# A change to a kernel

A Trainium2 kernel in Tile. Each change is traced through the code before it is run; then its result is given, and at the end why.

## The kernel

This version passes the check below. Parts that the changes do not touch are left out, as marked.

~~~python
from contextlib import ExitStack
import concourse.bass as bass
import concourse.tile as tile
from concourse import mybir
from concourse.masks import make_identity
from concourse._compat import with_exitstack
F32 = mybir.dt.float32
BF16 = mybir.dt.bfloat16
AF = mybir.ActivationFunctionType
ALU = mybir.AluOpType
PSUM = bass.MemoryType.PSUM
P = 128
GC = 2
GT = GC * P
D = 512
KD = D // P
E = 1024
KE = E // P
FF = 2048
KF = FF // P
TAPS = 4
HIST = TAPS - 1
# ... lines 23 to 27 left out
class Mixer:
    def __init__(self, name, heads, state, c_at, mup_z, mup_conv, eps, norm_after_gate):
        self.name = name
        self.heads = heads
        self.head = E // heads
        self.state = state
        self.mup_z = mup_z
        self.mup_conv = mup_conv
        self.eps = eps
        self.norm_after_gate = norm_after_gate
        self.conv = E + 2 * state
        self.tiles = self.conv // P
        self.z0 = 0
        self.h0 = E
        self.bc0 = 2 * E
        self.dt0 = E + self.conv
        self.cols = self.dt0 + heads
        self.c_tile, self.c_part = c_at
MIX_A = Mixer("a", 16, 64, (KE, 64), 1.0, 1.0, 1e-6, True)
MIX_B = Mixer("b", 64, 128, (KE + 1, 0), 0.25, 0.5, 1e-5, False)
# ... lines 48 to 81 left out
    gate_b,
    out_gamma,
    out_beta,
    out,
):
    nc = tc.nc
    NB, S, _ = x.shape
    NCH = S // P
    NT = NB * NCH
    const = ctx.enter_context(tc.tile_pool(name="const", bufs=1))
    xp = ctx.enter_context(tc.tile_pool(name="xp", bufs=6, reuse_waits="tile"))
    dr = ctx.enter_context(tc.tile_pool(name="dr", bufs=1, space=bass.MemoryType.DRAM))
    wts = ctx.enter_context(tc.tile_pool(name="wts", bufs=1))
    x_rows = x.rearrange("b (c p) d -> (b c) p d", p=P)
    out_rows = out.rearrange("b (c p) d -> (b c) p d", p=P)
    streams = [[x_rows[i] for i in range(NT)]]
    for part in ("a", "fa", "b"):
        streams.append([dr.tile([P, D], F32, tag=f"x{part}{i}", name=f"x{part}{i}") for i in range(NT)])
    streams.append([out_rows[i] for i in range(NT)])
    def load_x(src, i, name):
        t = xp.tile([P, D], F32, tag="x", name=name)
        (nc.sync if i % 2 == 0 else nc.gpsimd).dma_start(t, src[i])
        return t
    def load_big(tag, shape, src, name, parts):
        t = wts.tile(shape, F32, tag=tag, name=name)
        v = src.rearrange("(k p) n -> p k n", p=P)
        for i, (k0, k1, n0, n1) in enumerate(parts):
            eng = nc.sync if i % 2 == 0 else nc.gpsimd
            eng.dma_start(t[:, k0:k1, n0:n1], v[:, k0:k1, n0:n1])
        return t
    first_x = [load_x(x_rows, i, f"x_first{i}") for i in range(GC)]
    ident = const.tile([P, P], F32, tag="ident", name="ident")
    make_identity(nc, ident)
    ones = const.tile([P, P], F32, tag="ones", name="ones")
    nc.vector.memset(ones, 1.0)
    le = const.tile([P, P], F32, tag="le", name="le")
    nc.gpsimd.affine_select(
        out=le, in_=ones, compare_op=ALU.is_ge, fill=0.0, base=0, pattern=[[1, P]], channel_multiplier=-1
    )
    gt = const.tile([P, P], F32, tag="gt", name="gt")
    nc.gpsimd.affine_select(
        out=gt, in_=ones, compare_op=ALU.is_gt, fill=0.0, base=0, pattern=[[-1, P]], channel_multiplier=1
    )
    later = const.tile([P, P], BF16, tag="later", name="later")
    nc.vector.tensor_scalar(later, le, 1.0, -MASKED, ALU.subtract, ALU.mult)
    ident16 = const.tile([P, P], BF16, tag="ident16", name="ident16")
    nc.vector.tensor_copy(ident16, ident)
    neg_half = const.tile([P, 1], F32, tag="neg_half", name="neg_half")
    nc.vector.memset(neg_half, -0.5)
    def rsqrt(v):
        nc.gpsimd.tensor_tensor(v, v, neg_half[: v.shape[0]], ALU.pow)
    def layer_stats(pool, src, eps, tag, name, bufs=None):
        n = src.shape[0]
        st = pool.tile([P, 6], F32, tag=f"st_{tag}", name=f"st_{name}")
        nc.vector.bn_stats(st[:n], src)
        mv = pool.tile([P, 2], F32, tag=f"mv_{tag}", name=f"mv_{name}", bufs=bufs)
        nc.vector.bn_aggr(mv[:n], st[:n])
        nc.vector.tensor_scalar_add(mv[:n, 1:2], mv[:n, 1:2], eps)
        rsqrt(mv[:n, 1:2])
        return mv[:n]
    def normalize(dst, src, mv):
        nc.vector.tensor_scalar(dst, src, mv[:, 0:1], mv[:, 1:2], ALU.subtract, ALU.mult)
    def mixer(m, in_w, conv_w, conv_b, dt_bias, A_log, Dv, norm_w, out_w, src, dst, first):
        NH, HD, N = m.heads, m.head, m.state
        HB = 4
        HT = P // HD
        HALF = NH // 2
        CT = max(HD, 32)
        CG = P // CT
        HC = CT // HD
# ... lines 152 to 158 stand in the diff
            sm = stack.enter_context(tc.tile_pool(name=f"sm_{m.name}", bufs=2, reuse_waits="tile"))
            p_mm = stack.enter_context(tc.tile_pool(name=f"mm_{m.name}", bufs=3, space=PSUM))
            p_seg = stack.enter_context(tc.tile_pool(name=f"seg_{m.name}", bufs=1, space=PSUM))
            p_y = stack.enter_context(tc.tile_pool(name=f"y_{m.name}", bufs=1, space=PSUM))
            dram = stack.enter_context(tc.tile_pool(name=f"cs_{m.name}", bufs=2, space=bass.MemoryType.DRAM))
            def mm(name):
                return p_mm.tile([P, 512], F32, tag="mm", name=name)
            cuts = [(m.bc0, m.cols), (m.h0, m.h0 + 512), (m.h0 + 512, m.bc0), (m.z0, 512), (512, m.h0)]
            w_in = load_big(
                "w1", [P, KD, m.cols], in_w, f"w_in_{m.name}", [(0, KD, n0, n1) for n0, n1 in cuts]
            )
            cw = wk.tile([P, m.tiles, TAPS], F32, tag="cw", name=f"cw_{m.name}")
            nc.sync.dma_start(cw, conv_w)
            cb = wk.tile([P, m.tiles], F32, tag="cb", name=f"cb_{m.name}")
            nc.sync.dma_start(cb, conv_b)
            nw = wk.tile([P, KE], F32, tag="nw", name=f"nw_{m.name}")
            nc.sync.dma_start(nw, norm_w)
            dtb = wk.tile([P, NH], F32, tag="dtb", name=f"dtb_{m.name}")
            nc.sync.dma_start(dtb, dt_bias.partition_broadcast(P))
            Ab = wk.tile([P, NH], F32, tag="Ab", name=f"Ab_{m.name}")
            nc.sync.dma_start(Ab, A_log.partition_broadcast(P))
            Dc = wk.tile([P, KE], F32, tag="Dc", name=f"Dc_{m.name}")
            d_heads = Dv.rearrange("(e h) -> h e", h=HT)
            for h in range(HT):
                nc.sync.dma_start(
                    Dc[h * HD : (h + 1) * HD, :], d_heads[h : h + 1, :].to_broadcast([HD, KE])
                )
            w_out = load_big("w2", [P, KE, D], out_w, f"w_out_{m.name}", [(0, KE, 0, D)])
            nc.vector.tensor_scalar_mul(cw, cw, 0.5 * m.mup_conv)
            nc.vector.tensor_scalar_mul(cb, cb, 0.5)
            nc.vector.tensor_scalar_min(Ab, Ab, A_LOG_MAX)
            nc.scalar.activation(Ab, Ab, AF.Exp)
            nc.vector.tensor_scalar_mul(Ab, Ab, -A_SCALE)
            for e in range(KE):
                nc.vector.tensor_scalar_mul(w_out[:, e, :], w_out[:, e, :], nw[:, e : e + 1])
            hdts = [
                wk.tile([P, NH // HC, HW, HD], F32, tag=f"hdt{i}", name=f"hdt_{m.name}_{i}") for i in range(2)
            ]
            if HC > 1:
                for t in hdts:
                    nc.gpsimd.memset(t, 0.0)
            eye = ident.rearrange("p (r w) -> p r w", w=32)
            flags = wk.tile([P, TS + HB + 1], F32, tag="flags", name=f"flags_{m.name}")
            for i, at in enumerate([slice(t, t + 17, 16) for t in [*range(TS), *range(4, 4 + HB)]] + [slice(8, 9)]):
                nc.vector.tensor_reduce(flags[:, i : i + 1], eye[:, :, at], mybir.AxisListType.XY, ALU.add)
            pick, heads4, row8 = flags[:, :TS], flags[:, TS : TS + HB], flags[:, TS + HB :]
            pasts, sums = [], []
            for i in range(2):
                past = wk.tile([P, TS, P], F32, tag=f"past{i}", name=f"past_{m.name}_{i}")
                nc.vector.tensor_scalar_mul(past, pick.unsqueeze(2).to_broadcast([P, TS, P]), -1.0)
                nc.vector.tensor_scalar(past[:, :, 64:], past[:, :, 64:], row8, None, ALU.add)
                upto = wk.tile([P, HB, P], F32, tag=f"upto{i}", name=f"upto_{m.name}_{i}")
                nc.vector.tensor_copy(upto, heads4.unsqueeze(2).to_broadcast([P, HB, P]))
                nc.vector.scalar_tensor_tensor(
                    upto[:, :, :64], row8.unsqueeze(1).to_broadcast([P, HB, 64]), MASKED, upto[:, :, :64], ALU.mult, ALU.add
# ... lines 214 to 239 stand in the diff
                    for k in range(KD):
                        nc.tensor.matmul(
                            pd[:, :NH],
                            xnT[:, k, HIST + c * P : HIST + (c + 1) * P],
                            w_in[:, k, m.dt0 : m.dt0 + NH],
                            start=(k == 0),
# ... lines 246 to 275 stand in the diff
                        pcs[: 2 * HP, c * P : (c + 1) * P],
                        parts[:, c, :, :].rearrange("p i h -> p (i h)"),
                        le,
# ... lines 279 to 332 stand in the diff
                            nc.tensor.matmul(
                                pz[:, q * GT : (q + 1) * GT],
                                w_in[:, k, m.z0 + e * P : m.z0 + (e + 1) * P],
                                xnT[:, k, HIST:],
# ... lines 337 to 361 stand in the diff
                    for q in range(4):
                        nc.tensor.transpose(tp[:, q * P : (q + 1) * P], hs[half * 2 + q // 2][:, q % 2, cols], ident)
                    n = slice(half * HALF // HC, (half + 1) * HALF // HC)
# ... lines 365 to 371 stand in the diff
                    )
                    for r in range(2 * half, 2 * half + 2):
                        nc.gpsimd.tensor_mul(
                            hs[r][:, :, cols],
# ... lines 376 to 408 stand in the diff
                        for q in range(2):
                            at = slice(64 * q, 64 * q + 64)
                            nc.tensor.matmul(
                                sg_ps[at, r, :, at],
                                ident16[at, at],
                                later[at, at].unsqueeze(1).to_broadcast([64, HB, 64]),
                                start=True,
                                stop=False,
                                skip_group_check=True,
                            )
                    for r in range(4):
                        rows = slice(32 * r, 32 * r + 24)
                        nc.tensor.matmul(
                            sg_ps[:, r], past[rows, t, :], upto[rows], start=False, stop=True, skip_group_check=True
                        )
                    Ls = []
# ... lines 425 to 480 stand in the diff
                        sr = sq[:, 2 * r : 2 * r + 2, :]
                        if not m.norm_after_gate:
                            nc.scalar.activation(sr, yh, AF.Square)
                        nc.gpsimd.tensor_mul(yh, yh, zs[half * 2 + r][:, :, cols])
# ... lines 485 to 505 stand in the diff
                        nc.tensor.matmul(pst[:N, :], Bt, hdr[:, hsl], start=True, stop=True)
                        if begin:
# ... lines 508 to 539 stand in the diff
        stack = ExitStack()
        with stack:
            wk = stack.enter_context(tc.tile_pool(name=f"wk_f{r}", bufs=1, reuse_waits="tile"))
            sm = stack.enter_context(tc.tile_pool(name=f"sm_f{r}", bufs=4, reuse_waits="tile"))
            p_tp = stack.enter_context(tc.tile_pool(name=f"tp_f{r}", bufs=2, space=PSUM))
            p_g = stack.enter_context(tc.tile_pool(name=f"g_f{r}", bufs=2, space=PSUM))
            p_t = stack.enter_context(tc.tile_pool(name=f"t_f{r}", bufs=2, space=PSUM))
            p_c = stack.enter_context(tc.tile_pool(name=f"c_f{r}", bufs=2, space=PSUM))
            def row(src, tag, parts=P):
                t = wk.tile([parts, D], F32, tag=tag, name=f"{tag}_{r}")
                nc.gpsimd.dma_start(t, src.partition_broadcast(parts))
                return t
            def col(src, tag, n):
                t = wk.tile([P, n], F32, tag=tag, name=f"{tag}_{r}")
                nc.sync.dma_start(t, src)
                return t
            gw = wk.tile([P, KD, D], F32, tag="gw", name=f"gw_{r}")
            nc.gpsimd.dma_start(gw, gate_w.rearrange("(k p) n -> p k n", p=P))
            gb = row(gate_b, "gb")
            ing, inb = col(in_gamma, "ing", KD), col(in_beta, "inb", KD)
            agb, d2b = row(agg_b, "agb", NB), row(d2_b, "d2b", NB)
            png, pnb = col(pn_gamma, "png", KD), col(pn_beta, "pnb", KD)
            d1b = col(d1_b, "d1b", KF)
            w_agg = wk.tile([P, KD, D], F32, tag="aggbc", name=f"agg_{r}")
            nc.sync.dma_start(w_agg, agg_w.rearrange("(k p) n -> p k n", p=P))
            w_d1 = load_big("w1", [P, KD, FF], d1_w, f"d1_{r}", [(0, KD, q * D, (q + 1) * D) for q in range(FF // D)])
            d2_rows = d2_w.rearrange("(s r) n -> s r n", s=2)
            w_d2 = [load_big("w2", [P, KF // 2, D], d2_rows[0], f"d2a_{r}", [(0, KE, 0, D)])]
            t = wk.tile([P, KF // 2, D], F32, tag="d2b_w", name=f"d2b_w_{r}")
            nc.gpsimd.dma_start(t, d2_rows[1].rearrange("(k p) n -> p k n", p=P))
            w_d2.append(t)
            gam, bet, bcb = row(out_gamma, "gam"), row(out_beta, "bet"), row(bc_b, "bcb")
            def spread(ap):
                return ap.unsqueeze(2).to_broadcast([P, ap.shape[1], NB])
            def zero_columns(tag, n):
                t = wk.tile([P, n, 32], F32, tag=tag, name=f"{tag}_{r}")
                nc.gpsimd.memset(t, 0.0)
                return t
            tnT = zero_columns("tnT", KD)
            hT = zero_columns("hT", KF)
            sums = wk.tile([P, NB], F32, tag="sums", name=f"sums_{r}")
            nc.vector.tensor_copy(sums, ident[:, 0:NB])
            for g in range(1, CG):
                nc.vector.tensor_add(sums, sums, ident[:, 32 * g : 32 * g + NB])
            def to_columns(src, n, name):
                tp = p_c.tile([P, 512], F32, tag="c", name=name)
                for k in range(n):
                    nc.tensor.transpose(
                        tp[:, k * NB : (k + 1) * NB], src[:, k * P : (k + 1) * P], ident[:NB, :NB]
                    )
                return tp[:, : n * NB].rearrange("p (k b) -> p k b", k=n)
            def bank(name):
                return p_t.tile([P, D], F32, tag="t", name=name)
            def split_project(src, weight, name):
                ps = bank(name)
                n = len(weight)
                for k in range(n // CG):
                    for g in range(CG):
# ... lines 598 to 605 left out
                rows = wk.tile([P, D], F32, tag="rows", name=f"rows_{name}", bufs=2)
                nc.scalar.copy(rows, ps)
                ps = bank(f"sum_{name}")
# ... lines 609 to 618 left out
            th = wk.tile([NB, D], F32, tag="thought", name=f"thought_{r}")
# ... lines 620 to 622 left out
            for s in range(4):
# ... lines 624 to 628 left out
                ps = bank(f"d1_ps_{tag}")
# ... lines 630 to 638 left out
                hr = wk.tile([P, D], F32, tag="rows", name=f"hr_{tag}", bufs=2)
                nc.scalar.copy(hr, ps)
                tp = p_c.tile([P, 512], F32, tag="c", name=f"tph_{tag}")
# ... lines 642 to 645 left out
                bias = d1b.rearrange("p (g k) -> p k g", g=CG).unsqueeze(3).to_broadcast([P, KD, CG, NB])
# ... lines 647 to 650 left out
                ps = split_project(hT, [w_d2[k // KE][:, k % KE, :] for k in range(KF)], f"d2_ps_{tag}")
                nc.vector.tensor_add(th, th, ps)
            gated = []
            for i in range(NT):
                tag = f"{r}_{i}"
                xi = load_x(src, i, f"x_f{tag}")
                mv = layer_stats(sm, xi, 1e-5, "g", f"g{tag}", bufs=NT)
                nb = sm.tile([P, 1], F32, tag="nb", name=f"nb_{tag}", bufs=NT)
                nc.vector.scalar_tensor_tensor(nb, mv[:, 0:1], -1.0, mv[:, 1:2], ALU.mult, ALU.mult)
                xn = wk.tile([P, D], F32, tag="xn", name=f"xn_f{tag}", bufs=3)
                nc.scalar.activation(xn, xi, AF.Identity, bias=nb, scale=mv[:, 1:2])
                tp = p_tp.tile([P, 512], F32, tag="tp", name=f"tpg_{tag}")
                for k in range(KD):
                    nc.tensor.transpose(tp[:, k * P : (k + 1) * P], xn[:, k * P : (k + 1) * P], ident)
                xnT = wk.tile([P, KD, P], F32, tag="xnT", name=f"xnT_f{tag}", bufs=2)
                nc.scalar.copy(xnT.rearrange("p k t -> p (k t)"), tp)
                ps = p_g.tile([P, 512], F32, tag="g", name=f"g_ps_{tag}")
# ... lines 668 to 679 left out
            for b in range(NB):
                rep = wk.tile([P, KD, P], F32, tag="xnT", name=f"rep_{r}_{b}", bufs=2)
                nc.vector.tensor_copy(rep, thT[:, :, b : b + 1].to_broadcast([P, KD, P]))
                ps = bank(f"bc_ps_{r}_{b}")
# ... lines 684 to 688 left out
            for i in range(NT):
                tag = f"{r}_{i}"
                sg, nb, mv = gated[i]
                xi = load_x(src, i, f"x_g{tag}")
                nc.vector.scalar_tensor_tensor(sg, sg, 1.0, hbc[i // NCH], ALU.add, ALU.mult)
                o = wk.tile([P, D], F32, tag="xn", name=f"o_{tag}", bufs=3)
# ... lines 695 to 745 left out
def kernel(**inputs):
# ... lines 747 to 751 left out
    for name, lay in _INS:
# ... lines 753 to 755 left out
        args.append(nc.dram_tensor(f"in_{name}", a.shape, mybir.dt.from_np(a.dtype), kind="ExternalInput").ap())
    shape = inputs[_A + "x"].shape
    args.append(nc.dram_tensor("out_0", shape, F32, kind="ExternalOutput").ap())
# ... lines 759 to 762 left out
~~~

## The check

Each version is built for the chip and then run in the instruction-level simulator with its race detector on. The run must end, and the outputs must be finite and agree with the reference within bounds. A version can fail by a data race, a semaphore race, a deadlock, NaN or inf, wrong values, a read of memory that it has not written, or a refusal by the build. The simulator fills memory that was never written with NaN and refuses most reads of bytes that still belong to an earlier tile. Tile gives a tile its slot at its first write; tiles of one tag take their slots in the order in which the code first writes them, while other ready work may be reordered; a deadlock over slots is found when the kernel is built.

## Change 1, to the kernel above

~~~diff
--- before.py
+++ after.py
@@ -152,7 +152,8 @@
         HW = 2 * HC - 1
         TS = NH // 16
         HP = max(NH, 32)
-        LB = 3
+        LB = 4
+        FILL = 1.0
         stack = ExitStack()
         with stack:
             wk = stack.enter_context(tc.tile_pool(name=f"wk_{m.name}", bufs=1, reuse_waits="tile"))
@@ -214,26 +215,80 @@
                 )
                 pasts.append(past)
                 sums.append(upto)
-            def front(b, g, prev_xnT):
-                tag = f"{m.name}_{b}_{g}"
-                xnT = wk.tile([P, KD, HIST + GT], F32, tag="xnT", name=f"xnT_{tag}", bufs=2)
-                if g == 0:
+            gc = 0.5 * m.mup_z
+            class Group:
+                def __init__(self, b, g):
+                    self.b, self.g = b, g
+                    self.tag = f"{m.name}_{b}_{g}"
+                    self.xs = []
+                    for c in range(GC):
+                        i = b * NCH + g * GC + c
+                        self.xs.append(first[i] if i < len(first) else load_x(src, i, f"x_{self.tag}_{c}"))
+            def front(f, prev):
+                tag = f.tag
+                xnT = f.xnT = wk.tile([P, KD, HIST + GT], F32, tag="xnT", name=f"xnT_{tag}", bufs=2)
+                if prev is None:
                     nc.gpsimd.memset(xnT[:, :, 0:HIST], 0.0)
                 else:
-                    nc.gpsimd.tensor_copy(xnT[:, :, 0:HIST], prev_xnT[:, :, GT : GT + HIST])
-                xs = []
+                    nc.gpsimd.tensor_copy(xnT[:, :, 0:HIST], prev.xnT[:, :, GT : GT + HIST])
+                mv = sm.tile([P, GC, 2], F32, tag="mv_x", name=f"mv_{tag}")
                 for c in range(GC):
-                    i = b * NCH + g * GC + c
-                    xs.append(first[i] if i < len(first) else load_x(src, i, f"x_{tag}_{c}"))
-                    mv = layer_stats(sm, xs[c], 1e-5, "x", f"{tag}_{c}")
-                    xn = wk.tile([P, D], F32, tag="xn", name=f"xn_{tag}_{c}")
-                    normalize(xn, xs[c], mv)
+                    st = sm.tile([P, 6], F32, tag="st_x", name=f"st_{tag}_{c}")
+                    nc.vector.bn_stats(st, f.xs[c])
+                    nc.vector.bn_aggr(mv[:, c, :], st)
+                    nc.vector.tensor_scalar_add(mv[:, c, 1:2], mv[:, c, 1:2], 1e-5)
+                    rsqrt(mv[:, c, 1:2])
+                yield 0.0
+                xns = []
+                for c in range(GC):
+                    xn = wk.tile([P, D], F32, tag="xn", name=f"xn_{tag}_{c}", bufs=2)
+                    normalize(xn, f.xs[c], mv[:, c, :])
+                    xns.append(xn)
+                yield 0.0
+                for c in range(GC):
                     tp = mm(f"tpx_{tag}_{c}")
                     for k in range(KD):
-                        nc.tensor.transpose(tp[:, k * P : (k + 1) * P], xn[:, k * P : (k + 1) * P], ident)
+                        nc.tensor.transpose(tp[:, k * P : (k + 1) * P], xns[c][:, k * P : (k + 1) * P], ident)
                     nc.scalar.copy(
                         xnT[:, :, HIST + c * P : HIST + (c + 1) * P], tp.rearrange("p (k t) -> p k t", k=KD)
                     )
+                yield 0.9
+                f.Bc = wk.tile([N, GT], F32, tag="Bc", name=f"Bc_{tag}", bufs=2)
+                f.Cc = wk.tile([N, GT], F32, tag="Cc", name=f"Cc_{tag}", bufs=2)
+                f.hs = []
+                us = {}
+                def convolve(j):
+                    ps = mm(f"pc_{tag}_{j}")
+                    for k in range(KD):
+                        nc.tensor.matmul(
+                            ps[:, : HIST + GT],
+                            w_in[:, k, m.h0 + j * P : m.h0 + (j + 1) * P],
+                            xnT[:, k, :],
+                            start=(k == 0),
+                            stop=(k == KD - 1),
+                        )
+                    u = us[j] = wk.tile([P, GT], F32, tag="u", name=f"u_{tag}_{j}", bufs=3)
+                    nc.scalar.activation(
+                        u, ps[:, 0:GT], AF.Identity, bias=cb[:, j : j + 1], scale=cw[:, j, 0:1]
+                    )
+                    for k in range(1, TAPS):
+                        nc.vector.scalar_tensor_tensor(
+                            u, ps[:, k : k + GT], cw[:, j, k : k + 1], u, ALU.mult, ALU.add
+                        )
+                def silu(j):
+                    u = us.pop(j)
+                    th = wk.tile([P, GT], F32, tag="th", name=f"th_{tag}_{j}", bufs=2)
+                    nc.scalar.activation(th, u, AF.Tanh)
+                    if j >= KE:
+                        if j == KE:
+                            nc.vector.scalar_tensor_tensor(f.Bc, th[:N], 1.0, u[:N], ALU.add, ALU.mult)
+                        if j == m.c_tile:
+                            q = slice(m.c_part, m.c_part + N)
+                            nc.vector.scalar_tensor_tensor(f.Cc, th[q], 1.0, u[q], ALU.add, ALU.mult)
+                        return
+                    if j % 2 == 0:
+                        f.hs.append(wk.tile([P, 2, GT], F32, tag="h", name=f"h_{tag}_{j}", bufs=8))
+                    nc.vector.scalar_tensor_tensor(f.hs[-1][:, j % 2, :], th, 1.0, u, ALU.add, ALU.mult)
                 v = sm.tile([P, GC, NH], F32, tag="v", name=f"v_{tag}", bufs=1)
                 for c in range(GC):
                     pd = mm(f"pd_{tag}_{c}")
@@ -246,30 +301,41 @@
                             stop=(k == KD - 1),
                         )
                     nc.vector.tensor_add(v[:, c, :], pd[:, :NH], dtb)
-                dt = sm.tile([P, GC, NH], F32, tag="dt", name=f"dt_{tag}")
+                dt = f.dt = sm.tile([P, GC, NH], F32, tag="dt", name=f"dt_{tag}")
                 nc.vector.tensor_scalar_max(dt, v, 0.0)
                 nc.vector.scalar_tensor_tensor(v, dt, -2.0, v, ALU.mult, ALU.add)
-                exu = wk.tile([P, 512], F32, tag="t2k", name=f"exu_{tag}", bufs=3)
+                exu = wk.tile([P, 512], F32, tag="t2k", name=f"exu_{tag}", bufs=4)
                 ex, u1 = (exu[:, i * GC * NH : (i + 1) * GC * NH].rearrange("p (c h) -> p c h", c=GC) for i in (0, 1))
                 nc.scalar.activation(ex, v, AF.Exp)
+                yield 2.4
+                order = [*range(KE, m.tiles), *range(KE)]
+                convolve(order[0])
                 nc.vector.tensor_scalar_add(u1, ex, 1.0)
                 nc.scalar.activation(v, u1, AF.Ln)
+                yield 1.9
+                silu(order[0])
+                convolve(order[1])
                 nc.vector.tensor_add(dt, dt, v)
                 nc.vector.tensor_scalar_add(v, u1, -1.0)
                 nc.vector.tensor_sub(ex, ex, v)
                 nc.vector.reciprocal(u1, u1)
                 nc.vector.tensor_mul(ex, ex, u1)
                 nc.vector.tensor_add(dt, dt, ex)
-                a = sm.tile([P, GC, NH], F32, tag="a", name=f"a_{tag}")
+                a = f.a = sm.tile([P, GC, NH], F32, tag="a", name=f"a_{tag}")
                 nc.vector.tensor_mul(a, dt, Ab.unsqueeze(1).to_broadcast([P, GC, NH]))
                 nc.vector.tensor_scalar(a, a, A_MIN * A_SCALE, 1.0 / A_SCALE, ALU.max, ALU.mult)
-                parts = wk.tile([P, 512], F32, tag="t2k", name=f"parts_{tag}", bufs=3)
+                parts = wk.tile([P, 512], F32, tag="t2k", name=f"parts_{tag}", bufs=4)
                 parts = parts[:, : GC * 2 * HP].rearrange("p (c i h) -> p c i h", c=GC, i=2)
                 if HP > NH:
                     nc.gpsimd.memset(parts, 0.0)
                 hi, lo = parts[:, :, 0, :NH], parts[:, :, 1, :NH]
                 nc.vector.tensor_scalar(hi, a, A_ROUND, A_ROUND, ALU.add, ALU.subtract)
                 nc.vector.tensor_sub(lo, a, hi)
+                yield 1.9
+                silu(order[1])
+                convolve(order[2])
+                yield 1.9
+                silu(order[2])
                 pcs = mm(f"pcs_{tag}")
                 for c in range(GC):
                     nc.tensor.matmul(
@@ -279,54 +345,24 @@
                         start=True,
                         stop=True,
                     )
-                ncs = wk.tile([P, 512], F32, tag="t2k", name=f"ncs_{tag}", bufs=3)
+                ncs = wk.tile([P, 512], F32, tag="t2k", name=f"ncs_{tag}", bufs=4)
                 ncs = ncs[:, :GT].rearrange("p (c l) -> p c l", c=GC)
                 nc.scalar.mul(
                     ncs[: 2 * HP], pcs[: 2 * HP, :GT].rearrange("p (c l) -> p c l", c=GC), -1.0
                 )
-                cs = dram.tile([2, NH, GC, P], F32, tag="cs", name=f"csd_{tag}")
+                f.cs = dram.tile([2, NH, GC, P], F32, tag="cs", name=f"csd_{tag}")
                 for i in range(2):
-                    nc.sync.dma_start(cs[i], ncs[i * HP : i * HP + NH])
-                Bc = wk.tile([N, GT], F32, tag="Bc", name=f"Bc_{tag}", bufs=2)
-                Cc = wk.tile([N, GT], F32, tag="Cc", name=f"Cc_{tag}", bufs=2)
-                hs = []
-                for j in [*range(KE, m.tiles), *range(KE)]:
-                    ps = mm(f"pc_{tag}_{j}")
-                    for k in range(KD):
-                        nc.tensor.matmul(
-                            ps[:, : HIST + GT],
-                            w_in[:, k, m.h0 + j * P : m.h0 + (j + 1) * P],
-                            xnT[:, k, :],
-                            start=(k == 0),
-                            stop=(k == KD - 1),
-                        )
-                    u = wk.tile([P, GT], F32, tag="u", name=f"u_{tag}_{j}", bufs=2)
-                    nc.scalar.activation(
-                        u, ps[:, 0:GT], AF.Identity, bias=cb[:, j : j + 1], scale=cw[:, j, 0:1]
-                    )
-                    for k in range(1, TAPS):
-                        nc.vector.scalar_tensor_tensor(
-                            u, ps[:, k : k + GT], cw[:, j, k : k + 1], u, ALU.mult, ALU.add
-                        )
-                    th = wk.tile([P, GT], F32, tag="th", name=f"th_{tag}_{j}", bufs=2)
-                    nc.scalar.activation(th, u, AF.Tanh)
-                    if j >= KE:
-                        if j == KE:
-                            nc.vector.scalar_tensor_tensor(Bc, th[:N], 1.0, u[:N], ALU.add, ALU.mult)
-                        if j == m.c_tile:
-                            q = slice(m.c_part, m.c_part + N)
-                            nc.vector.scalar_tensor_tensor(Cc, th[q], 1.0, u[q], ALU.add, ALU.mult)
-                        continue
-                    if j % 2 == 0:
-                        hs.append(wk.tile([P, 2, GT], F32, tag="h", name=f"h_{tag}_{j}", bufs=8))
-                    nc.vector.scalar_tensor_tensor(hs[-1][:, j % 2, :], th, 1.0, u, ALU.add, ALU.mult)
-                return xs, xnT, dt, a, cs, Bc, Cc, hs
-            gc = 0.5 * m.mup_z
-            def gates(b, g, xnT):
-                zs = []
+                    nc.sync.dma_start(f.cs[i], ncs[i * HP : i * HP + NH])
+                yield 0.5
+                for n in range(3, len(order)):
+                    convolve(order[n])
+                    if n > 3:
+                        silu(order[n - 1])
+                    yield 1.9
+                f.zs = []
+                ready = lambda: silu(order[-1])
                 for r in range(KE // 2):
-                    tag = f"{m.name}_{b}_{g}_{r}"
-                    pz = mm(f"pz_{tag}")
+                    pz = mm(f"pz_{tag}_{r}")
                     for q in range(2):
                         e = 2 * r + q
                         for k in range(KD):
@@ -337,25 +373,69 @@
                                 start=(k == 0),
                                 stop=(k == KD - 1),
                             )
-                    tz = wk.tile([P, 512], F32, tag="t2k", name=f"tz_{tag}", bufs=3)
+                        if q == 0:
+                            ready()
+                        yield 1.75
+                    tz = wk.tile([P, 512], F32, tag="t2k", name=f"tz_{tag}_{r}", bufs=4)
                     nc.scalar.activation(tz, pz, AF.Tanh, scale=gc)
-                    z = wk.tile([P, 2, GT], F32, tag="z", name=f"z_{tag}", bufs=8)
-                    nc.vector.scalar_tensor_tensor(z.rearrange("p e t -> p (e t)"), tz, 1.0, pz, ALU.add, ALU.mult)
-                    zs.append(z)
-                return zs
+                    z = wk.tile([P, 2, GT], F32, tag="z", name=f"z_{tag}_{r}", bufs=8)
+                    f.zs.append(z)
+                    def ready(z=z, tz=tz, pz=pz):
+                        nc.vector.scalar_tensor_tensor(
+                            z.rearrange("p e t -> p (e t)"), tz, 1.0, pz, ALU.add, ALU.mult
+                        )
+                ready()
+                yield 0.0
             def heads_of(ap):
                 return ap.rearrange("p (h d) -> p h d", d=HD)
             def over_head(ap, parts, n):
                 return ap.unsqueeze(2).to_broadcast([parts, n, HD])
             def packed(t, n):
                 return t[:, n, 0::2, :]
-            def chunk(b, g, c, fr, zs, Sp):
-                xs, xnT, dt, a, cs, Bc, Cc, hs = fr
-                ci = g * GC + c
-                i = b * NCH + ci
+            def lay_sums(f, c):
+                i = f.b * NCH + f.g * GC + c
+                past, upto = pasts[i % 2], sums[i % 2]
+                for r in range(4):
+                    h0, step = (r // 2 * 8 + r % 2, 2) if CG == 4 else (4 * r, 1)
+                    rows = f.cs.rearrange("i (t h) c l -> i t h c l", t=TS)[:, :, h0 : h0 + 3 * step + 1 : step, c, :]
+                    for j in range(2):
+                        p0 = 32 * r + 16 * j
+                        nc.sync.dma_start(upto[p0 : p0 + TS], rows[j])
+                        nc.sync.dma_start(past[p0 + 4 : p0 + 8], rows[j].rearrange("t h l -> h t l"))
+            state = {"S": None, "tail": iter(())}
+            def tail(f, c, sqs):
+                i = f.b * NCH + f.g * GC + c
+                tag = f"{m.name}_{i}"
+                cols = slice(c * P, (c + 1) * P)
+                ssq = mm(f"ssq_{tag}")
+                for e in range(KE):
+                    nc.tensor.matmul(
+                        ssq[:, 0:1], sqs[e // 4][:, e % 4, :], ones[:, 0:1], start=(e == 0), stop=(e == KE - 1)
+                    )
+                rs = sm.tile([P, 1], F32, tag="rs", name=f"rs_{tag}", bufs=1)
+                nc.vector.tensor_scalar(rs, ssq[:, 0:1], 1.0 / E, m.eps, ALU.mult, ALU.add)
+                rsqrt(rs)
+                yield
+                pout = mm(f"pout_{tag}")
+                for e in range(KE):
+                    nc.tensor.matmul(
+                        pout, f.hs[e // 2][:, e % 2, cols], w_out[:, e, :], start=(e == 0), stop=(e == KE - 1)
+                    )
+                    if e == KE // 2 - 1:
+                        nc.vector.tensor_scalar_mul(rs, rs, gc)
+                        yield
+                nc.vector.scalar_tensor_tensor(f.xs[c], pout, rs, f.xs[c], ALU.mult, ALU.add)
+                nc.sync.dma_start(dst[i], f.xs[c])
+                yield
+            def chunk(f, c, following):
+                ci = f.g * GC + c
+                i = f.b * NCH + ci
                 tag = f"{m.name}_{i}"
                 cols = slice(c * P, (c + 1) * P)
                 begin, end = ci == 0, ci == NCH - 1
+                hs, zs, a, Bc, Cc = f.hs, f.zs, f.a, f.Bc, f.Cc
+                past, upto = pasts[i % 2], sums[i % 2]
+                last = state["tail"]
                 hdt = hdts[i % 2]
                 for half in range(2):
                     tp = mm(f"tph_{tag}_{half}")
@@ -365,7 +445,7 @@
                     nc.vector.tensor_mul(
                         packed(hdt, n),
                         tp.rearrange("p (n u d) -> p n u d", u=HC, d=HD),
-                        dt[:, c, half * HALF : (half + 1) * HALF]
+                        f.dt[:, c, half * HALF : (half + 1) * HALF]
                         .rearrange("p (n u) -> p n u", u=HC)
                         .unsqueeze(3)
                         .to_broadcast([P, HALF // HC, HC, HD]),
@@ -376,33 +456,22 @@
                             hs[r][:, :, cols],
                             Dc[:, 2 * r : 2 * r + 2].unsqueeze(2).to_broadcast([P, 2, P]),
                         )
-                past, upto = pasts[i % 2], sums[i % 2]
-                for r in range(4):
-                    h0, step = (r // 2 * 8 + r % 2, 2) if CG == 4 else (4 * r, 1)
-                    rows = cs.rearrange("i (t h) c l -> i t h c l", t=TS)[:, :, h0 : h0 + 3 * step + 1 : step, c, :]
-                    for j in range(2):
-                        p0 = 32 * r + 16 * j
-                        nc.sync.dma_start(upto[p0 : p0 + TS], rows[j])
-                        nc.sync.dma_start(past[p0 + 4 : p0 + 8], rows[j].rearrange("t h l -> h t l"))
-                pg = mm(f"pg_{tag}")
-                nc.tensor.matmul(pg[:, :P], Bc[:, cols], Cc[:, cols], start=True, stop=True)
+                    if half == 0:
+                        yield 1.5
+                misc = mm(f"misc_{tag}")
+                nc.tensor.matmul(misc[:, :P], Bc[:, cols], Cc[:, cols], start=True, stop=True)
+                for q, w in enumerate((le, gt, ones)):
+                    nc.tensor.matmul(misc[:, P + q * NH : P + (q + 1) * NH], w, a[:, c, :], start=True, stop=True)
+                nc.tensor.transpose(misc[:, P + 3 * NH : P + 3 * NH + N], Bc[:, cols], ident[:N, :N])
                 Gm = wk.tile([P, P], F32, tag="Gm", name=f"Gm_{tag}", bufs=2)
-                nc.vector.tensor_mul(Gm, pg[:, :P], le)
-                if not begin:
-                    pe = mm(f"pe_{tag}")
-                    nc.tensor.matmul(pe[:, :NH], le, a[:, c, :], start=True, stop=True)
-                    el = sm.tile([P, NH], F32, tag="el", name=f"el_{tag}", bufs=1)
-                    nc.scalar.activation(el, pe[:, :NH], AF.Exp)
-                if not end:
-                    pr = mm(f"pr_{tag}")
-                    nc.tensor.matmul(pr[:, :NH], gt, a[:, c, :], start=True, stop=True)
-                    er = sm.tile([P, NH], F32, tag="er", name=f"er_{tag}", bufs=1)
-                    nc.scalar.activation(er, pr[:, :NH], AF.Exp)
-                if not begin and not end:
-                    pt = mm(f"pt_{tag}")
-                    nc.tensor.matmul(pt[:N, :NH], ones[:, :N], a[:, c, :], start=True, stop=True)
-                    et = sm.tile([P, NH], F32, tag="et", name=f"et_{tag}", bufs=1)
-                    nc.scalar.activation(et[:N], pt[:N, :NH], AF.Exp)
+                nc.vector.tensor_mul(Gm, misc[:, :P], le)
+                ea = sm.tile([P, 3, NH], F32, tag="ea", name=f"ea_{tag}", bufs=1)
+                nc.scalar.activation(ea, misc[:, P : P + 3 * NH].rearrange("p (q h) -> p q h", q=3), AF.Exp)
+                el, er, et = ea[:, 0, :], ea[:, 1, :], ea[:, 2, :]
+                Bt = wk.tile([P, N], F32, tag="Bt", name=f"Bt_{tag}")
+                nc.scalar.copy(Bt, misc[:, P + 3 * NH : P + 3 * NH + N])
+                next(last, None)
+                yield 1.5
                 def decays(t):
                     sg_ps = p_seg.tile([P, 4, HB, P], F32, tag="seg", name=f"seg_{tag}_{t}")
                     for r in range(4):
@@ -425,56 +494,55 @@
                     for r0 in (0, 2):
                         L = wk.tile([P, 2, HB, P], F32, tag="L", name=f"L_{tag}_{t}_{r0}", bufs=LB)
                         nc.scalar.activation(L, sg_ps[:, r0 : r0 + 2], AF.Exp)
+                        Ls.append(L)
+                    return Ls
+                def weigh(Ls):
+                    for L in Ls:
                         Lr = L.rearrange("p r h l -> p (r h) l")
                         nc.vector.tensor_mul(Lr, Lr, Gm.unsqueeze(1).to_broadcast([P, 2 * HB, P]))
-                        Ls.append(L)
-                    return Ls
-                sqs = []
-                for half in range(2):
-                    hsl = slice(half * 512, (half + 1) * 512)
-                    if CG == 4:
-                        todo = [(t, r, L[:, r % 2]) for t in (2 * half, 2 * half + 1) for r, L in zip(range(4), [L for L in decays(t) for _ in range(2)])]
-                    else:
-                        if half == 0:
-                            Ls = decays(0)
-                        todo = [(0, 2 * half + i, Ls[half][:, i]) for i in range(2)]
+                def inner(t, r, L, py, started):
+                    for hq in range(HB):
+                        if CG == 4:
+                            e, cg, u = 2 * t + r // 2, hq, r % 2
+                        else:
+                            e, cg, u = 2 * r + hq // 2, hq % 2, 0
+                        h = e * HT + cg * HC + u
+                        nc.tensor.matmul(
+                            py[cg * CT : (cg + 1) * CT, e % 4, :],
+                            hdt[:, h // HC, u : u + HC, :],
+                            L[:, r % 2, hq, :],
+                            start=not started[cg],
+                            stop=False,
+                            skip_group_check=True,
+                        )
+                        started[cg] = True
+                tmps = []
+                def from_state():
+                    for half in range(2):
+                        hsl = slice(half * 512, (half + 1) * 512)
+                        po = mm(f"po_{tag}_{half}")
+                        nc.tensor.matmul(po, Cc[:, cols], state["S"][:, hsl], start=True, stop=True)
+                        tmp = wk.tile([P, 512], F32, tag="yo", name=f"yo_{tag}_{half}", bufs=2)
+                        nc.vector.tensor_mul(
+                            heads_of(tmp), heads_of(po), over_head(el[:, half * HALF : (half + 1) * HALF], P, HALF)
+                        )
+                        tmps.append(tmp)
+                def open_y(half):
                     py = p_y.tile([P, 4, P], F32, tag="y", name=f"py_{tag}_{half}")
                     if not begin:
-                        po = mm(f"po_{tag}_{half}")
-                        nc.tensor.matmul(po, Cc[:, cols], Sp[:, hsl], start=True, stop=True)
-                        tmp = wk.tile([P, 512], F32, tag="t2k", name=f"yo_{tag}_{half}", bufs=3)
-                        nc.vector.tensor_mul(
-                            heads_of(tmp),
-                            heads_of(po),
-                            over_head(el[:, half * HALF : (half + 1) * HALF], P, HALF),
-                        )
                         for q in range(4):
                             nc.tensor.matmul(
                                 py[:, q, :],
-                                tmp[:, q * P : (q + 1) * P],
+                                tmps[half][:, q * P : (q + 1) * P],
                                 ident,
                                 start=(q == 0),
                                 stop=False,
                                 skip_group_check=True,
                             )
-                    started = [not begin] * CG
-                    for t, r, L in todo:
-                        for hq in range(HB):
-                            if CG == 4:
-                                e, cg, u = 2 * t + r // 2, hq, r % 2
-                            else:
-                                e, cg, u = 2 * r + hq // 2, hq % 2, 0
-                            h = e * HT + cg * HC + u
-                            nc.tensor.matmul(
-                                py[cg * CT : (cg + 1) * CT, e % 4, :],
-                                hdt[:, h // HC, u : u + HC, :],
-                                L[:, hq, :],
-                                start=not started[cg],
-                                stop=False,
-                                skip_group_check=True,
-                            )
-                            started[cg] = True
-                    sq = wk.tile([P, 4, P], F32, tag="t2k", name=f"sq_{tag}_{half}", bufs=3)
+                    return py, [not begin] * CG
+                sqs = []
+                def close_y(half, py):
+                    sq = wk.tile([P, 4, P], F32, tag="sq", name=f"sq_{tag}_{half}", bufs=4)
                     for r in range(2):
                         yh = hs[half * 2 + r][:, :, cols]
                         nc.vector.tensor_add(yh, py[:, 2 * r : 2 * r + 2, :], yh)
@@ -485,21 +553,10 @@
                         if m.norm_after_gate:
                             nc.scalar.activation(sr, yh, AF.Square, scale=gc)
                     sqs.append(sq)
-                if not end:
-                    hdr = wk.tile([P, E], F32, tag="hdr", name=f"hdr_{tag}")
-                    nc.gpsimd.tensor_mul(
-                        hdr.rearrange("p (n u d) -> p n u d", u=HC, d=HD),
-                        packed(hdt, slice(0, NH // HC)),
-                        er.rearrange("p (n u) -> p n u", u=HC).unsqueeze(3).to_broadcast([P, NH // HC, HC, HD]),
-                    )
-                    tp = mm(f"tpb_{tag}")
-                    nc.tensor.transpose(tp[:, :N], Bc[:, cols], ident[:N, :N])
-                    Bt = wk.tile([P, N], F32, tag="Bt", name=f"Bt_{tag}")
-                    nc.scalar.copy(Bt, tp[:, :N])
-                    if begin:
-                        Sp = wk.tile([N, E], F32, tag="S", name=f"S_{tag}")
-                    else:
-                        nc.gpsimd.tensor_mul(heads_of(Sp), heads_of(Sp), over_head(et[:N], N, NH))
+                def to_state():
+                    if end:
+                        state["S"] = None
+                        return
                     for half in range(2):
                         hsl = slice(half * 512, (half + 1) * 512)
                         pst = mm(f"pst_{tag}_{half}")
@@ -508,32 +565,100 @@
                             nc.vector.tensor_copy(Sp[:, hsl], pst[:N, :])
                         else:
                             nc.vector.tensor_add(Sp[:, hsl], Sp[:, hsl], pst[:N, :])
-                ssq = mm(f"ssq_{tag}")
-                for e in range(KE):
-                    nc.tensor.matmul(
-                        ssq[:, 0:1], sqs[e // 4][:, e % 4, :], ones[:, 0:1], start=(e == 0), stop=(e == KE - 1)
+                    state["S"] = Sp
+                L0 = decays(0)
+                next(last, None)
+                if not begin:
+                    from_state()
+                if not end:
+                    hdr = wk.tile([P, E], F32, tag="hdr", name=f"hdr_{tag}")
+                    nc.gpsimd.tensor_mul(
+                        hdr.rearrange("p (n u d) -> p n u d", u=HC, d=HD),
+                        packed(hdt, slice(0, NH // HC)),
+                        er.rearrange("p (n u) -> p n u", u=HC).unsqueeze(3).to_broadcast([P, NH // HC, HC, HD]),
                     )
-                rs = sm.tile([P, 1], F32, tag="rs", name=f"rs_{tag}", bufs=1)
-                nc.vector.tensor_scalar(rs, ssq[:, 0:1], 1.0 / E, m.eps, ALU.mult, ALU.add)
-                rsqrt(rs)
-                nc.vector.tensor_scalar_mul(rs, rs, gc)
-                pout = mm(f"pout_{tag}")
-                for e in range(KE):
-                    nc.tensor.matmul(
-                        pout, hs[e // 2][:, e % 2, cols], w_out[:, e, :], start=(e == 0), stop=(e == KE - 1)
-                    )
-                nc.vector.scalar_tensor_tensor(xs[c], pout, rs, xs[c], ALU.mult, ALU.add)
-                nc.sync.dma_start(dst[i], xs[c])
-                return Sp
+                    if begin:
+                        Sp = wk.tile([N, E], F32, tag="S", name=f"S_{tag}")
+                    else:
+                        Sp = state["S"]
+                        nc.gpsimd.tensor_mul(heads_of(Sp), heads_of(Sp), over_head(et[:N], N, NH))
+                yield 1.5
+                weigh(L0)
+                if CG == 4:
+                    L1 = decays(1)
+                    next(last, None)
+                    yield 2.0
+                    weigh(L1)
+                    py, on = open_y(0)
+                    for r in range(4):
+                        inner(0, r, L0[r // 2], py, on)
+                    L2 = decays(2)
+                    yield 2.5
+                    weigh(L2)
+                    for r in range(4):
+                        inner(1, r, L1[r // 2], py, on)
+                    close_y(0, py)
+                    to_state()
+                    yield 2.0
+                    L3 = decays(3)
+                    yield 2.5
+                    weigh(L3)
+                    py, on = open_y(1)
+                    for r in range(4):
+                        inner(2, r, L2[r // 2], py, on)
+                    yield 2.0
+                    for r in range(4):
+                        inner(3, r, L3[r // 2], py, on)
+                    close_y(1, py)
+                else:
+                    next(last, None)
+                    yield 2.5
+                    to_state()
+                    yield 1.5
+                    for half in range(2):
+                        py, on = open_y(half)
+                        for r in range(2):
+                            inner(0, 2 * half + r, L0[half], py, on)
+                        close_y(half, py)
+                        yield 4.0
+                if following is not None:
+                    lay_sums(*following)
+                state["tail"] = tail(f, c, sqs)
+                yield 2.0
             groups = [(b, g) for b in range(NB) for g in range(NCH // GC)]
-            fr, Sp = front(*groups[0], None), None
-            zs = gates(*groups[0], fr[1])
-            for n, (b, g) in enumerate(groups):
-                for c in range(GC):
-                    Sp = chunk(b, g, c, fr, zs, Sp)
-                if n + 1 < len(groups):
-                    fr = front(*groups[n + 1], fr[1])
-                    zs = gates(*groups[n + 1], fr[1])
+            with tc.manual_schedule(
+                engines={
+                    mybir.EngineType.PE,
+                    mybir.EngineType.DVE,
+                    mybir.EngineType.Activation,
+                    mybir.EngineType.Pool,
+                }
+            ):
+                f = Group(*groups[0])
+                for _ in front(f, None):
+                    pass
+                lay_sums(f, 0)
+                coming = Group(*groups[1])
+                for n in range(len(groups)):
+                    ahead, pieces = coming, iter(())
+                    if ahead is not None:
+                        pieces = front(ahead, f if ahead.b == f.b else None)
+                    coming = Group(*groups[n + 2]) if n + 2 < len(groups) else None
+                    due = 0.0
+                    for c in range(GC):
+                        following = (f, c + 1) if c + 1 < GC else (None if ahead is None else (ahead, 0))
+                        for us in chunk(f, c, following):
+                            due += us * FILL
+                            while due > 0.0:
+                                piece = next(pieces, None)
+                                if piece is None:
+                                    break
+                                due -= piece
+                    for _ in pieces:
+                        pass
+                    f = ahead
+                for _ in state["tail"]:
+                    pass
     def ffn(r, src, dst):
         CG = P // 32
         KQ = KF // CG
~~~

### Trace

1. The hunks in order.
 - LB goes 3 to 4 and FILL is new.
 - `front` becomes a generator on a `Group` that loads its x tiles in the constructor. Among the tags touched: xnT, xn (2), mv_x, st_x, u (3), th, t2k (4).
 - The gates move into `front`, and `z` is written by a delayed `ready`.
 - `lay_sums` and `tail` are split out.
 - `chunk` becomes a generator. One `misc` bank replaces pg, pe, pr, pt and tpb, and one `ea` replaces el, er and et.
 - Besides `ea`, new tags are `sq` (4) and `yo` (2). `weigh`, `inner`, `open_y`, `close_y` and `to_state` are new.
 - The driver runs under `tc.manual_schedule` for PE, DVE, Activation and Pool.

2. What does the schedule fix? Those four engines are named, so their instructions should keep the order of the code. The builder's own text for this call is not printed. On such an engine, a tile's first write must come after every access of the tile whose slot it takes, or after accesses that can proceed without it. The tags follow under that reading.

3. PSUM: mm 3 banks, seg 4x4x128x4 = 8 KiB = 4 banks, y 1 bank, 8 in total. Can mm run dry across a yield? `convolve` reads its bank before returning. A pause in the gates leaves one open `pz`. While a piece runs, `pz_r` and `pz_{r+1}` are both open until `ready()`. `tail` leaves `pout` half done across one pause. Worst case: two pz plus pout = 3, or pz, pout and one `po` = 3. `po` of half 1 waits for the DVE product of half 0, which is earlier in the code. Three banks suffice.

4. `misc`: 128 + 3·NH + N columns is 128+192+128 = 448 for B and 240 for A, both at most 512. Each write there is a single group with start=True. The Trainium skill's PSUM page says such a start clears bits and not data, so the earlier columns survive. Nothing accumulates there. The readers Gm, ea and Bt all come before the yield.

5. L, four slots, mixer B (HD 16, CT 32, CG 4): L0 takes two and L1 two. `decays(2)` follows the `inner(0, ...)` calls that end L0, and `decays(3)` follows `inner(1, ...)`. The next chunk's L0 follows `inner(2, ...)`. Mixer A (CG 2) uses two per chunk. `L[:, r % 2, hq, :]` picks the half that `L0[half]` or `L0[r // 2]` holds. The seg tile is read by two Exp instructions before its next write.

6. u, three slots: conv 0, silu 0, conv 1, silu 1, conv 2, silu 2, conv 3, conv 4, silu 3, and so on. The final silu is the first `ready()`. At most two are live, and `if n > 3` neither skips nor repeats a silu. t2k goes exu, parts, ncs, tz0 to tz3, each consumed in order.

7. h, eight slots: group n+1's h needs group n-1's four, whose last reader is the tail of chunk (n-1, 1), run inside chunk (n, 0). Does `front` get there first? Before the third `next(last, None)` the budget is 1.5 + 1.5 + 1.5. The pieces cost 0, 0, 0.9, 2.4, 1.9, so only the first `convolve` has been issued. The third `next` finishes `pout` over hs, and the first h write comes later. The tail has three yields and each chunk has three nexts, in both branches. sq: two new per chunk against two held by the tail, so four fit. Bc, Cc, dt, a, xnT and z have their n-1 readers already issued.

8. `lay_sums(ahead, 0)` reads `f.cs` of the next group. Is it set? Before the last lay_sums of n the budget is about 33, and reaching cs needs roughly 9.5, so it exists. It writes `pasts[(i+1) % 2]`, last read by chunk i-1. `Sp` is assigned before `to_state` runs, and `from_state` reads S before the Pool decay.

9. Space for B: wk is about 119 KiB with the new tags, weights 37888 + 16384 bytes, x 12 KiB, the rest a few KiB; about 190 KiB against roughly 208 usable. It fits.

10. x, six slots, pool `xp`. Each Group, but for mixer A's group 0, which takes its two from `first`, allocates two in its constructor: `(nc.sync if i % 2 == 0 else nc.gpsimd).dma_start(t, src[i])`. Before the loop, groups 0 and 1 hold four. At n = 0, `coming = Group(*groups[n + 2])` takes slots five and six. At n = 1, `Group(groups[3])` loads tiles 6 and 7 before chunk (1, 0) has issued anything. Tile 0 (group 0, c = 0) was finished by its tail inside chunk (0, 1), so tile 6 takes its slot on sync. Which slot is there for tile 7? Live are tile 1, tiles 2 and 3, tiles 4 and 5, and tile 6: six. Tile 1 is still to be read by the deferred tail of chunk (0, 1): `nc.vector.scalar_tensor_tensor(f.xs[c], pout, rs, f.xs[c], ALU.mult, ALU.add)`, then the store.

11. Can that tail run while tile 7 waits? Tile 7 has c = 1 and i = 7 (odd; `b * NCH + g * GC + 1` is odd, since NCH is split by GC = 2), so `nc.gpsimd` issues its load, on the Pool queue. The Trainium skill's DMA page says a wait is made by the issuing sequencer before dispatch. Behind it in Pool order stand chunk (1, 0)'s `nc.gpsimd.tensor_mul(hs[r]...)` and then the tail's `rsqrt(rs)`, which is `nc.gpsimd.tensor_tensor(... ALU.pow)`. The DVE instruction that ends tile 1 needs `rs`, hence that pow. The load waits for tile 1's release, the release waits for the pow, and the pow is behind the load on Pool. That is a cycle.

12. Does it need n = 1 with n + 2 < len(groups), so at least four groups? The shape of x is left out. The removed `if not begin and not end` case suggests NCH above 2, and an x pool of six suggests NT above six, but neither proves it. The removed code loaded x inside `front`, after the whole chunk including its stores, so no tail was outstanding at a load.

13. Weighing: every other tag, bank and index checked closes by code order. The x pool needs seven tiles at n = 1 with six slots, and the seventh's load blocks the engine its release needs. The forecast is a deadlock over slots, found at the build, unless Pool-issued DMAs escape the manual order or there are fewer than four groups.

Verdict before the run: it deadlocks (chance of passing: 23 in 100).

### Result

The version deadlocked.

~~~text
DeadlockException: Deadlock detected!
Tile d1_0_8806 (needed by I-8808, InstDMACopy from kernel.py::110) is waiting for a slot of tag 'w1' of pool 'wts' (bufs=1); all of that tag's slots are held by w_in_a_200.
Tile d2a_0_8811 (needed by I-8812, InstDMACopy from kernel.py::110) is waiting for a slot of tag 'w2' of pool 'wts' (bufs=1); all of that tag's slots are held by w_out_a_219.
Tile x_a_0_3_1_1023 (needed by I-1024, InstDMACopy from kernel.py::103) is waiting for a slot of tag 'x' of pool 'xp' (bufs=6); all of that tag's slots are held by x_a_0_1_0_519, x_a_0_1_1_521, x_a_0_2_0_523, x_a_0_2_1_525, x_a_0_3_0_1021, x_first1_164.
If the tiles on a line above must be live at the same time, raise bufs= for their tag or give some of them another tag.
  line 884, in kernel: with tile.TileContext(nc) as tc:
~~~

## Trying a fix

Steps 10 and 11 found this. `x_a_0_3_1_1023` is tile 7, `x_first1_164` is tile 1, and the other five holders are tiles 2 to 6, filling `bufs=6`. The `w1` and `w2` lines wait behind the stuck mixer. Issued on Pool with six slots, the load must follow tile 1's tail.

~~~diff
--- before.py
+++ after.py
@@ -644,5 +644,4 @@
                     if ahead is not None:
                         pieces = front(ahead, f if ahead.b == f.b else None)
-                    coming = Group(*groups[n + 2]) if n + 2 < len(groups) else None
                     due = 0.0
                     for c in range(GC):
@@ -655,4 +654,6 @@
                                     break
                                 due -= piece
+                        if c == 0:
+                            coming = Group(*groups[n + 2]) if n + 2 < len(groups) else None
                     for _ in pieces:
                         pass
~~~

Chunk (n, 0) drains the previous group's last tail with its three `next` calls, so Pool has issued the pow before the moved load. Live tiles are then two each of groups n, n+1 and n+2: six. No space is added, and `coming` is set before the next iteration needs it. The remaining risk is a fault the deadlock hid, in another tag, in total space or in values; the traced counts make that less likely than a pass. Chance of passing: 80 in 100.

The patched version passed the check.

The pass confirms that, with `coming` built after the first chunk, the build orders without a deadlock and the outputs agree; the patched version was not run on a chip. That `w1` and `w2` only waited behind the mixer is borne out. The patch cures the cycle. It gives up one chunk of prefetch lead.

## Why change 1 failed

The rule: under `tc.manual_schedule` an instruction that waits for a slot on a listed engine, a load issued there included, holds back everything written after it on that engine, so the release of the slot must not need a later instruction of that engine, directly or through another engine. `mybir.EngineType.Pool` is in the list, and both the load and `rsqrt` are issued there. Before the change, the whole chunk with its pow and store stood ahead of the next `front`, which did the loading.

On a chip. The build stops while the instructions are being ordered, so no program exists and nothing reaches a chip.

The trace in hindsight. The forecast was right. Steps 10 and 11 decided it, and step 10's live set is the set of holders in the message.

Step 2 rested on a reading of `manual_schedule`, whose text is not printed, and step 12 left the group count open. The result settles both doubts: x_a_0_3_1 proves a fourth group, and Pool-issued loads did not escape the order. The pass of the patched version bears out the finding of step 13 that the other tags and banks close by code order.

To carry over. When a change prefetches tiles further ahead and postpones the last reader of older ones under a manual order, count the live tiles at each load against `bufs`. For a load that must wait, check whether its issuing engine is held to code order and also owes an instruction to the release it waits for.
